# A change to a kernel

A Trainium2 kernel in raw Bass. Each change is traced through the code before it is run; then its result is given, and at the end why.

## The inputs

The reference program's inputs, by name, type and shape:

~~~text
x: float32 [8, 112, 256]
ctx_1024: float32 [8, 375, 256]
condB_tau: float32 [8]
fside_BxS2_0: float32 [8, 375]
condB_pt: float32 [8]
_lenS2: int32 [8]
L0_xcond_Wq: float32 [256, 256]
L0_xcond_bq: float32 [256]
L0_xcond_Wk: float32 [256, 256]
L0_xcond_bk: float32 [256]
L0_xcond_Wv: float32 [256, 256]
L0_xcond_bv: float32 [256]
L0_xcond_Wo: float32 [256, 256]
L0_xcond_bo: float32 [256]
L0_ffn_w1: float32 [1024, 256]
L0_ffn_conv_w: float32 [1024, 1, 3]
L0_ffn_conv_b: float32 [1024]
L0_ffn_w2: float32 [256, 1024]
L1_xcond_W_a: float32 [256, 256]
L1_xcond_W_c: float32 [256, 512]
L1_ffn_W1: float32 [8, 256, 1024]
L1_ffn_b1: float32 [8, 1024]
L1_ffn_W2: float32 [8, 1024, 256]
L1_ffn_b2: float32 [8, 256]
L1_ffn_Wr: float32 [256, 8]
L1_ffn_br: float32 [8]
~~~

## The kernel

This version passes the check below. Parts that the changes do not touch are left out, as marked.

~~~python
import concourse.bass as bass
from concourse import mybir
from contextlib import ExitStack, nullcontext
def pixart_block(nc, A, out):
    fp32 = mybir.dt.float32
    bf16 = mybir.dt.bfloat16
    i32 = mybir.dt.int32
    ALU = mybir.AluOpType
    ACT = mybir.ActivationFunctionType
    X = mybir.AxisListType.X
    B, T, D = A["x"].shape
    L = A["ctx_1024"].shape[1]
    NH, DK = 16, 16
    KT = 3
    LT = L // KT
    DC = D // 128
# ... lines 17 to 23 stand in the diff
    FB = F1 + D
# ... lines 25 to 31 left out
    MAGIC = 12582912.0
# ... lines 33 to 35 left out
    with ctx:
        def sb(name, shape, dt=fp32):
            return ctx.enter_context(nc.sbuf_tensor(name, shape, dt))
        def sem(name):
            return ctx.enter_context(nc.semaphore(name))
        def dram(name, shape, dt=fp32):
            return nc.dram_tensor(name, shape, dt).ap()
# ... lines 43 to 52 left out
        EW = DC * F1 + M1 * D
        W = sb("W", [128, NE, EW])
# ... lines 55 to 64 left out
        pexp = [carve(KT * HG * T).rearrange("p (k n) -> p k n", k=KT) for _ in range(2)]
        vaug = [carve(KT * NH * 32).rearrange("p (k h c) -> p k h c", k=KT, h=NH) for _ in range(2)]
# ... lines 67 to 79 stand in the diff
        WvT = sb("WvT", [128, DC, D])
# ... lines 81 to 97 stand in the diff
        expo = sb("expo", [128, 1])
# ... lines 99 to 108 left out
        def hb(rows, *dims, dt=fp32):
            n = 1
            for d in dims:
                n *= d
            words = n if dt == fp32 else (n + 1) // 2
            a = used[0]
            used[0] += words
            assert used[0] <= HOLD, used[0]
            v = hold[0:rows, a:a + words]
            if dt != fp32:
                v = v.bitcast(dt)
            if len(dims) == 2:
                v = v.rearrange("p (a b) -> p a b", a=dims[0])
# ... lines 122 to 128 stand in the diff
        qr = hb(128, DC, T)
# ... lines 130 to 136 left out
        xn = hb(T, D)
# ... lines 138 to 146 stand in the diff
        zero = hb(128, D + 1)
# ... lines 148 to 154 left out
        tT = hb(128, DC, T)
# ... lines 156 to 179 left out
        oh, m_d3, m_e3, base = (hb(T, B, NE) for _ in range(4))
# ... lines 181 to 188 left out
        tid = hb(128, 4).bitcast(i32)
# ... lines 190 to 196 stand in the diff
        nm = sb("nm", [T, 3, NH], bf16)
        nmT = sb("nmT", [3 * NH, T], bf16)
        bst = sb("bst", [T, 4, 6])
        mv = sb("mv", [T, 4, 2])
# ... lines 201 to 208 stand in the diff
        ps = ctx.enter_context(nc.psum_tensor("ps", [128, 8, 512], fp32))
        pS = [ps[:, i, :] for i in range(3)]
        pU = ps[:, 3, :]
        pO = ps[:, 4, :]
        pAB = ps[:, 5:7, :]
        pC = ps[:, 7, :]
# ... lines 215 to 217 left out
        alT_sb = sem("alT_sb")
# ... lines 219 to 250 stand in the diff
        dve_step = sem("dve_step")
# ... lines 252 to 267 left out
        idents = sem("idents")
# ... lines 269 to 293 left out
        ones_made = sem("ones_made")
# ... lines 295 to 303 left out
        q_written = sem("q_written")
# ... lines 305 to 310 stand in the diff
        sc_ps = sem("sc_ps")
# ... lines 312 to 314 left out
        t_ps = sem("t_ps")
# ... lines 316 to 326 stand in the diff
        prep_ps = sem("prep_ps")
# ... lines 328 to 363 left out
        def batch(f):
            def stage(b, *part):
                if 0 <= b < B:
                    f(b, *part)
            return stage
# ... lines 369 to 382 stand in the diff
                    rows(b)
            @batch
            def p_stackk(b):
# ... lines 386 to 395 left out
                sp.dma_start(kst[b % 2][KS:KD], d_delta[b].unsqueeze(1).to_broadcast([3, NH, L])).then_inc(kst_loaded, 16)
# ... lines 397 to 412 left out
            def u_cx(b):
                if b >= 1:
                    sp.wait_ge(c_ps, b)
                sp.dma_start(cx_t[:, :, :], A["ctx_1024"][b].rearrange("(k p) d -> p k d", p=LT)).then_inc(cxt_loaded, 16)
            @batch
            def u_mask(b):
# ... lines 419 to 423 left out
                sp.dma_start(msk[:, :, :], d_mask[b].partition_broadcast(T).rearrange("t (k l) -> t k l", k=3)).then_inc(msk_loaded, 16)
# ... lines 425 to 439 left out
            def w_eb(b):
                if b == 0:
# ... lines 442 to 444 left out
                    sp.wait_ge(filled, 4)
# ... lines 446 to 470 stand in the diff
                p_stackq(i + 1)
# ... lines 472 to 493 left out
        def _(pe):
            def mm(o, l, r, start, stop):
                return pe.matmul(o, lhsT=l, rhs=r, start=start, stop=stop, skip_group_check=True)
# ... lines 497 to 593 stand in the diff
                    for k in range(DC):
                        last = mm(pAB[:, 1, D + T * m:D + T * m + T], WqT[:, k, m, :], xn0T[:, k, :], k == 0, k == DC - 1)
                last.then_inc(q_ps, 1)
            @batch
            def a_scores(b, h):
# ... lines 599 to 601 left out
                if b >= 1 and h < 3:
                    pe.wait_ge(exp_done, KT * NG * b - 2 + h)
                if h >= 3:
                    pe.wait_ge(mx_done, NH * b + h - 2)
                mm(pS[h % 3][0:T, 0:L], qst[b % 2][0:KD, h, :], kst[b % 2][0:KD, h, :], True, True).then_inc(s_ps, 1)
            @batch
            def a_max(b):
# ... lines 609 to 611 left out
                tr(pOb[0:3 * NH, 0:T], nm[:, :, :].rearrange("p t h -> p (t h)"), idb).then_inc(nmT_ps, 1)
            @batch
            def a_scoresT(b, g):
                if g == 0:
                    pe.wait_ge(nm_loaded, 16 * (b + 1))
                for t in range(KT):
                    n = KT * g + t
                    if n >= 3:
                        pe.wait_ge(exp_done, KT * NG * b + n - 2)
# ... lines 621 to 625 left out
            def a_pv(b, g):
# ... lines 627 to 629 left out
                pe.wait_ge(exp_done, KT * NG * b + KT * (g + 1))
                for t in range(KT):
                    for j in range(HG):
                        last = mm(pO[32 * j:32 * j + 32, T * g:T * g + T], vaug[b % 2][0:LT, t, HG * g + j, :],
                                  pexp[g % 2][0:LT, t, T * j:T * j + T], t == 0, t == KT - 1)
                last.then_inc(pv_ps, 1)
# ... lines 636 to 643 stand in the diff
                    last = tr(pC[0:T, 128 * g:128 * g + 128], osb[:, T * g:T * g + T], idf)
# ... lines 645 to 658 left out
            def t_xqT(b):
                pe.wait_ge(xq_ready, b + 1)
                for k in range(DC):
                    tr(pCb[:, T * k:T * k + T], xq[:, 128 * k:128 * k + 128], idb)
# ... lines 663 to 668 stand in the diff
                for m in range(M0 // 2):
# ... lines 670 to 674 left out
            def t_amcT(b):
                pe.wait_ge(amc_ready, b + 1)
                tr(pC[0:T, 0:128], amc[:, :], idf).then_inc(amcT_ps, 1)
            @batch
            def t_dg2(b):
                pe.wait_ge(dg2_ready, b + 1)
                mm(pC[:, 128:128 + T], onesf[0:T, :], dg[:, :], True, True).then_inc(dg2_ps, 1)
# ... lines 682 to 688 left out
            def u_xn2T(b):
# ... lines 690 to 694 left out
                for k in range(DC):
                    last = tr(pU[:, T * k:T * k + T], xm[:, 128 * k:128 * k + 128], idf)
# ... lines 697 to 704 stand in the diff
                        last = mm(pU[:, T * m:T * m + T], Wa[:, k, 128 * m:128 * m + 128], xn2T[:, k, :], k == 0, k == DC - 1)
                last.then_inc(t_ps, 1)
            @batch
# ... lines 708 to 714 stand in the diff
                pe.wait_ge(al_ready, b + 1)
                for t in range(KT):
# ... lines 717 to 734 left out
            def u_router(b):
# ... lines 736 to 741 left out
                for k in range(DC):
                    last = mm(pU[0:T, 256:256 + NE], cT[:, k, :], Wr[:, k, :], k == 0, k == DC - 1)
# ... lines 744 to 752 stand in the diff
                a_pv(i - 2, 3)
# ... lines 754 to 764 left out
# ... lines 765 to 771 stand in the diff
                u_alT(i - 3)
# ... lines 773 to 779 stand in the diff
# ... lines 780 to 788 left out
# ... lines 789 to 798 stand in the diff
            mm(pC[0:T, 0:B * NE], tri[0:T, 0:T], ohb.rearrange("t b e -> t (b e)"), True, False)
# ... lines 800 to 862 left out
        def _(act):
            def copy(dst, src):
                return act.activation(dst, src, ACT.Copy)
            def load_expert(e):
                act.dma_start(W[:, e, 0:DC * F1].rearrange("p (k f) -> p k f", k=DC),
# ... lines 868 to 919 stand in the diff
# ... lines 920 to 930 left out
# ... lines 931 to 940 stand in the diff
            @batch
            def p_kf(b):
                if b == 0:
                    act.wait_ge(bk4_made, 1)
# ... lines 945 to 953 left out
                copy(kt3[:, :, 0, :], kf).then_inc(kh_made, 1)
            @batch
            def p_km(b):
                act.wait_ge(kr_made, b + 1)
                copy(kt3[:, :, 1, :], kr).then_inc(km_made, 1)
# ... lines 959 to 971 left out
            def p_qh(b):
# ... lines 973 to 975 left out
                copy(qt3[:, :, 0, :], qf[:, :, :]).then_inc(qh_made, 1)
            @batch
            def p_qm(b):
                act.wait_ge(qr_made, b + 1)
                copy(qt3[:, :, 1, :], qr[:, :, :]).then_inc(qm_made, 1)
            @batch
            def a_exp(b, g):
                for t in range(KT):
                    n = KT * g + t
                    act.wait_ge(st_ps, KT * NG * b + n + 1)
                    if b >= 1 or g >= 2:
                        act.wait_ge(pv_ps, NG * b + g - 1)
                    act.activation(pexp[g % 2][0:LT, t, :], pS[n % 3][0:LT, 0:HG * T], ACT.Exp).then_inc(exp_done, 1)
            @batch
            def t_osb(b):
# ... lines 991 to 993 left out
                copy(osb[:, :], pO[:, 0:HG * T]).then_inc(o_evac, 1)
            @batch
            def t_onT(b):
# ... lines 997 to 999 left out
                copy(onT[:, :, :], pC[:, 0:DC * T].rearrange("p (k t) -> p k t", k=DC)).then_inc(onT_sb, 1)
            @batch
            def t_xqT(b):
# ... lines 1003 to 1007 left out
                copy(xqT[:, :, :], pCb[:, 0:DC * T].rearrange("p (k t) -> p k t", k=DC))
# ... lines 1009 to 1016 stand in the diff
                for m in range(half * M0 // 2, (half + 1) * M0 // 2):
                    last = act.activation(yc[:, m, :], hs[:, m, 1:1 + T], ACT.Identity, bias=cb[:, m:m + 1], scale=cw[:, m, 1:2])
                last.then_inc(yc_done, 1)
            @batch
            def t_tanh(b, half):
                act.wait_ge(y_ready, 2 * b + half + 1)
# ... lines 1023 to 1027 left out
            def u_xn2T(b):
# ... lines 1029 to 1031 left out
                copy(xn2T[:, :, :], pU[:, 0:DC * T].rearrange("p (k t) -> p k t", k=DC)).then_inc(xn2T_sb, 1)
            @batch
            def u_t(b):
                act.wait_ge(t_ps, b + 1)
                if b >= 1:
                    act.wait_ge(sc_ps, b)
                copy(tT[:, :, :], pU[:, 0:DC * T].rearrange("p (k t) -> p k t", k=DC)).then_inc(t_sb, 1)
            @batch
            def u_e(b):
# ... lines 1041 to 1043 left out
                act.activation(al[:, :], scr, ACT.Exp, bias=tiny[:, 8:9], accum_out=tiny[:, 9:10]).then_inc(e_ready, 1)
            @batch
            def u_alT(b):
# ... lines 1047 to 1049 left out
                copy(alT[:, :, :], pU[0:LT, 0:KT * T].rearrange("p (k t) -> p k t", k=KT)).then_inc(alT_sb, 1)
            @batch
            def u_c(b):
# ... lines 1053 to 1055 left out
                copy(cT[:, :, :], pU[:, 0:DC * T].rearrange("p (k t) -> p k t", k=DC)).then_inc(c_sb, 1)
            @batch
            def u_thx(b):
# ... lines 1059 to 1061 left out
                act.activation(thx[:, :], pU[0:T, 0:D], ACT.Tanh).then_inc(thx_ready, 1)
            @batch
            def u_router(b):
                act.wait_ge(xn3T_ps, b + 1)
# ... lines 1066 to 1078 stand in the diff
                u_e(i - 3)
# ... lines 1080 to 1091 left out
# ... lines 1092 to 1103 stand in the diff
            act.wait_ge(sel_ready, 1)
            total = blocks(act)
            for j in range(NB):
                with filled_block(act, total, j):
                    for n in range(2):
# ... lines 1109 to 1111 left out
                        act.activation(hx[:, j % 2, 512 * n:512 * n + 512], ps[:, 2 * (j % 2) + n, :], ACT.Gelu)\
# ... lines 1113 to 1120 stand in the diff
            pool.memset(expo[:, :], -0.5).then_inc(ones_made, 1)
# ... lines 1122 to 1131 stand in the diff
            def w_fill(b, n):
# ... lines 1133 to 1147 left out
            def w_eb(b, n):
                if b == 0:
# ... lines 1150 to 1152 left out
                    if n == 1:
                        pool.wait_ge(eb_step, 1)
                        pool.tensor_tensor(ebn, ebn, eb3[:, 0, :], ALU.subtract).then_inc(eb_step, 1)
# ... lines 1156 to 1158 left out
                    if n == 3:
                        pool.wait_ge(eb_step, 3)
                        pool.tensor_tensor(eb3[:, 2, :], ebn, eb3[:, 1, :], ALU.subtract).then_inc(eb_made, 1)
# ... lines 1162 to 1167 left out
            def p_kr(b):
# ... lines 1169 to 1171 left out
                pool.tensor_tensor(kr, kf, kt3[:, :, 0, :], ALU.subtract).then_inc(kr_made, 1)
# ... lines 1173 to 1243 left out
        def _(dve):
            steps = [0]
            def step(ins):
                steps[0] += 1
                ins.then_inc(dve_step, 1)
                dve.wait_ge(dve_step, steps[0])
            def tt(o, a, b, op):
                return dve.tensor_tensor(o, a, b, op)
            def ts(o, a, s1, s2, op0, op1):
                return dve.tensor_scalar(o, a, s1, s2, op0, op1)
            dve.wait_ge(prep_loaded, 16)
            step(ts(prep8[:, 2, :], prep8[:, 0, :], 0.25, None, ALU.mult, ALU.bypass))
            step(dve.tensor_copy(prepb[:, 0, :], prep8[:, 2, :]))
# ... lines 1257 to 1268 stand in the diff
                    dve.wait_ge(win_loaded, 32)
# ... lines 1270 to 1278 left out
                    tt(prep8[:, 2, :], prep8[:, 2, :], prep8[:, 2, :], ALU.mult).then_inc(mask_made, 1)
            @batch
            def w_sum(b, i):
                if b == 0 and i < 2:
# ... lines 1283 to 1296 stand in the diff
                if b == 0:
                    if part == 0:
# ... lines 1299 to 1307 stand in the diff
                ts(ve[:, which:which + 1], mv[:, which, 1:2], EPS, None, ALU.add, ALU.bypass).then_inc(ln_in[which], 1)
# ... lines 1309 to 1319 left out
                ln(x0[b % 2][:, :], 0, b, xn0[:, :]).then_inc(xn0_ready, 1)
# ... lines 1321 to 1328 stand in the diff
                    last = ts(qf[:, m, :], pAB[:, 1, D + T * m:D + T * m + T], bq[:, m:m + 1], tau[:, b:b + 1],
                              ALU.add, ALU.mult)
                last.then_inc(q_evac, 1)
            @batch
            def a_max(b, h):
                dve.wait_ge(s_ps, NH * b + h + 1)
                dve.tensor_reduce(mx[:, h:h + 1], pS[h % 3][0:T, 0:L], X, ALU.max).then_inc(mx_done, 1)
            @batch
            def a_neg(b):
# ... lines 1338 to 1343 left out
                tt(nm[:, 2, :], nr[:, :], nm[:, 1, :], ALU.subtract).then_inc(nm_ready, 1)
# ... lines 1345 to 1352 left out
            def t_norm(b):
                dve.wait_ge(oT_ps, b + 1)
                heads = pC[0:T, :].rearrange("t (h c) -> t h c", h=NH)
                dve.reciprocal(rs[:, :], heads[:, :, DK:DK + 1].rearrange("t h o -> t (h o)")).then_inc(recip_done, 1)
# ... lines 1357 to 1359 left out
                tt(on[:, :].rearrange("t (h d) -> t h d", h=NH), heads[:, :, 0:DK],
                   rs[:, :].unsqueeze(2).to_broadcast([T, NH, DK]), ALU.mult).then_inc(on_ready, 1)
# ... lines 1362 to 1367 left out
            def t_x1(b):
                dve.wait_ge(oproj_ps, b + 1)
                dve.wait_ge(x0b_ready, b + 1)
                tt(x1[:, :], pC[0:T, 0:D], x0b[b % 2][:, :], ALU.add).then_inc(x1_done, 1)
                dve.wait_ge(x1_done, b + 1)
                ln_stats(x1[:, :], 1)
# ... lines 1374 to 1380 stand in the diff
                step(dve.tensor_reduce(tiny[:, 4:5], xn[:, :], X, ALU.max, apply_absolute_value=True))
# ... lines 1382 to 1386 left out
                ts(dg[:, :], idf[0:T, 0:T], tiny[:, 1:2], None, ALU.mult, ALU.bypass).then_inc(xq_ready, 1)
            @batch
            def t_h(b, half):
                dve.wait_ge(xqT_sb, b + 1)
                dve.wait_ge(h_ps, 2 * b + half + 1)
# ... lines 1392 to 1394 left out
                tt(hs[:, m0:m0 + M0 // 2, 1:1 + T], pC[:, 0:M0 // 2 * T].rearrange("p (m t) -> p m t", t=T),
                   stB[:, :].unsqueeze(1).to_broadcast([128, M0 // 2, T]), ALU.mult).then_inc(h_evac, 1)
            @batch
            def t_conv(b, half):
                dve.wait_ge(h_evac, 2 * b + half + 1)
                dve.wait_ge(yc_done, 2 * b + half + 1)
# ... lines 1401 to 1410 left out
            def t_silu(b, half):
                dve.wait_ge(th_ready, 2 * b + half + 1)
                ms = slice(half * M0 // 2, (half + 1) * M0 // 2)
                dve.scalar_tensor_tensor(th[:, ms, :], th[:, ms, :], 1.0, yc[:, ms, :], ALU.add, ALU.mult).then_inc(g_made, 1)
# ... lines 1415 to 1452 left out
            def u_sc(b):
                dve.wait_ge(sc_ps, b + 1)
# ... lines 1455 to 1460 left out
                ts(tiny[:, 8:9], tiny[:, 6:7], -1.0, None, ALU.mult, ALU.bypass).then_inc(sc_done, 1)
# ... lines 1462 to 1477 left out
            def u_lg(b):
                dve.wait_ge(r_ps, b + 1)
                tt(lgall[:, b, :], pU[0:T, 256:256 + NE], br_b[:, :], ALU.add).then_inc(lg_ready, 1)
            for i in range(-1, B + 3):
                t_x2(i - 3)
# ... lines 1483 to 1489 stand in the diff
                t_x1(i - 2)
# ... lines 1491 to 1498 left out
                u_al(i - 3)
# ... lines 1500 to 1506 stand in the diff
                    a_max(i - 1, n)
# ... lines 1508 to 1542 left out
            tt(m_d3, lgall[:, :, :], bc(m_g[:, 0, :]), ALU.subtract).then_inc(m_d, 1)
# ... lines 1544 to 1561 left out
            dve.tensor_copy(selx, sel.unsqueeze(2).to_broadcast([3 * NE, NB, 128])).then_inc(sel_ready, 1)
            def e_xT(j):
# ... lines 1564 to 1566 left out
                dve.tensor_copy(xsT[:, j % 2], pC[:, 0:D].rearrange("p (k t) -> p k t", k=DC)).then_inc(xT_sb, 1)
# ... lines 1568 to 1578 left out
            def e_y(j):
# ... lines 1580 to 1582 left out
                dve.scalar_tensor_tensor(ysb[:, j % 2, :], pO[:, 0:D], xsb[:, j % 4, XW - 2:XW - 1], xsb[:, j % 4, D:2 * D],
                                         ALU.mult, ALU.add).then_inc(y_sb, 1)
# ... lines 1585 to 1588 left out
            for j in range(NB):
# ... lines 1590 to 1592 left out
                with filled_block(dve, total, j):
# ... lines 1594 to 1603 stand in the diff
    from concourse import mybir as _mybir
    from concourse.bass_utils import run_bass_kernel_spmd as _run
    nc = _bacc.Bacc("TRN2", target_bir_lowering=False, num_devices=1)
    arrays, aps = {}, {}
    for name in _INS:
# ... lines 1609 to 1614 stand in the diff
    return r.results[0]["out_x"]
~~~

## The check

Each version is built for the chip and then run in the instruction-level simulator with its race detector on. The run must end, and the outputs must be finite and agree with the reference within bounds. A version can fail by a data race, a semaphore race, a deadlock, NaN or inf, wrong values, a read of memory that it has not written, or a refusal by the build. The simulator fills memory that was never written with NaN and refuses most reads of bytes that still belong to an earlier tile. The race detector takes semaphore waits and drains, with what follows from them, as order. Queue order serves between TensorE's matmuls and transposes, except in the row-tile case below; on another engine it does not order a compute instruction's write after an earlier compute instruction's read, whatever the distance. It also counts as data races, when nothing orders them, two engines on one PSUM bank and 32-partition quadrant, reads included; two matmuls from different row tiles of one tiling mode into one bank and quadrant; and two Pool instructions in which different Q7 cores both read or both write the same 16 partitions, the cores being counted from each operand's start partition. A wait on an engine's compute instruction covers its earlier compute instructions. Most reads of SBUF or PSUM bytes last written under another tensor's name are refused, padding included.

## Change 1, to the kernel above

~~~diff
--- before.py
+++ after.py
@@ -17,7 +17,7 @@
     HM = NH // DC
     HG = 4
     NG = NH // HG
-    F0 = A["L0_ffn_w1"].shape[0]
+    F0 = A["w1T"].shape[1] // DC
     M0 = F0 // 128
     NE, _, F1 = A["L1_ffn_W1"].shape
     M1 = F1 // 128
@@ -67,13 +67,8 @@
         kf = carve(DC * L).rearrange("p (m l) -> p m l", m=DC)
         kr = carve(DC * L).rearrange("p (m l) -> p m l", m=DC)
         kt3 = carve(3 * DC * L // 2).bitcast(bf16).rearrange("p (m t l) -> p m t l", t=3, m=DC)
-        st3 = W[:, NE - 1, :]
-        nat_qkv = st3[:, 0:3 * 512].rearrange("p (w m d) -> p w m d", w=3, m=DC)
-        nat_o = st3[:, 1536:2048].rearrange("p (m d) -> p m d", m=DC)
-        nat_c = st3[:, 2048:3072].rearrange("p (m d) -> p m d", m=DC)
         nat_f = [W[:, 2, i * 2048:(i + 1) * 2048] for i in range(2)]
         qw_a = [W[:, 1, i * 2048:(i + 1) * 2048] for i in range(2)]
-        qw_b = [W[:, 0, i * 1024:(i + 1) * 1024].bitcast(bf16) for i in range(2)]
         eb3 = W[0:NE, 0, 2048:2048 + 3 * FB // 2].bitcast(bf16).rearrange("e (t f) -> e t f", t=3)
         WqT = sb("WqT", [128, DC, DC, 128])
         WkT = sb("WkT", [128, DC, DC, 128])
@@ -81,17 +76,21 @@
         WoT = sb("WoT", [128, DC, D])
         WcT = sb("WcT", [128, 2 * DC, D])
         Wa = sb("Wa", [128, DC, D])
-        Wr = sb("Wr", [128, DC, NE])
         w1T = sb("w1T", [128, DC, F0], bf16)
         w2T = sb("w2T", [128, M0, D], bf16)
-        bq = sb("bq", [128, DC])
+        C_ID, C_BQ, C_BK, C_BV, C_CW, C_CB, C_WR, C_TAU, C_BO, C_BR, C_END = CONST_COLS
+        consts = sb("consts", [128, C_END])
+        idf = consts[:, C_ID:C_BQ]
+        bq = consts[:, C_BQ:C_BK]
+        bk = consts[:, C_BK:C_BV]
+        bv = consts[:, C_BV:C_CW]
+        cw = consts[:, C_CW:C_CB].rearrange("p (m j) -> p m j", j=3)
+        cb = consts[:, C_CB:C_WR]
+        Wr = consts[:, C_WR:C_TAU].rearrange("p (k e) -> p k e", e=NE)
+        tau = consts[:, C_TAU:C_BO]
+        bo_b = consts[0:T, C_BO:C_BR]
+        br_b = consts[0:T, C_BR:C_END]
         bk4 = sb("bk4", [128, DC])
-        bv = sb("bv", [128, DC])
-        bo_b = sb("bo_b", [T, D])
-        br_b = sb("br_b", [T, NE])
-        cw = sb("cw", [128, M0, 3])
-        cb = sb("cb", [128, M0])
-        idf = sb("idf", [128, 128])
         idb = sb("idb", [128, 128], bf16)
         onesf = sb("onesf", [128, 128])
         onesb = sb("onesb", [128, 128], bf16)
@@ -122,7 +121,6 @@
             if len(dims) == 3:
                 v = v.rearrange("p (a b c) -> p a b c", a=dims[0], b=dims[1])
             return v
-        cx = hb(LT, KT, D)
         xn0 = hb(T, D)
         xn0T = hb(128, DC, T)
         qf = hb(128, DC, T)
@@ -138,9 +136,9 @@
         xq = hb(T, D, dt=bf16)
         xqT = hb(128, DC, T, dt=bf16)
         amc = hb(128, T)
-        cxT = [None] * 3
-        for n in range(3):
-            cxT[(B + n) % 3] = hb(128, DC, L)
+        cxT = [None] * 4
+        for n in range(4):
+            cxT[(B + n) % 4] = hb(128, DC, L)
         FREE = used[0] - DC * L
         cx_t = hb(LT, KT, D)
         x2 = hb(T, D)
@@ -190,7 +188,6 @@
         selx = w1T[0:3 * NE, :, :].rearrange("p k f -> p (k f)")[:, 0:NB * 128].rearrange("p (j c) -> p j c", j=NB)
         ebt = w2T[0:3 * NE, :, :].rearrange("p m d -> p (m d)")[:, 0:FB]
         lgall = sb("lgall", [T, B, NE])
-        tau = sb("tau", [128, B])
         mx = sb("mx", [T, NH])
         rs = sb("rs", [T, NH])
         nr = sb("nr", [T, NH])
@@ -201,8 +198,6 @@
         ve = sb("ve", [T, 4])
         rstd = sb("rstd", [T, 4])
         tiny = sb("tiny", [T, 16])
-        brow = kf[0:1].rearrange("o m l -> o (m l)")[:, 0:2 * D].rearrange("o (w d) -> o w d", w=2)
-        bperm = kr[0:1].rearrange("o m l -> o (m l)")[:, 0:2 * D].rearrange("o (w d) -> o w d", w=2)
         mi = sb("mi", [T, B], i32)
         m_g = sb("m_g", [T, 8, B])
         tri = sb("tri", [T, T], bf16)[:, :]
@@ -219,32 +214,27 @@
         al_ready = sem("al_ready")
         amcT_ps = sem("amcT_ps")
         amc_ready = sem("amc_ready")
-        bias_loaded = sem("bias_loaded")
         qr_made = sem("qr_made")
         qm_made = sem("qm_made")
         qh_made = sem("qh_made")
         bo_made = sem("bo_made")
         wscl_made = sem("wscl_made")
         win_loaded = sem("win_loaded")
-        tr_w = sem("tr_w")
-        qkvT_sb = sem("qkvT_sb")
-        qkv_loaded = sem("qkv_loaded")
         mask_written = sem("mask_written")
         mask_made = sem("mask_made")
         f_loaded = sem("f_loaded")
         eb_step = sem("eb_step")
         delta_written = sem("delta_written")
         delta_made = sem("delta_made")
-        co_loaded = sem("co_loaded")
         bk4_made = sem("bk4_made")
-        bperm_made = sem("bperm_made")
         c_ps = sem("c_ps")
         c_sb = sem("c_sb")
         cnt_ps = sem("cnt_ps")
         const_loaded = sem("const_loaded")
-        cxT_ps = sem("cxT_ps")
-        cxT_sb = sem("cxT_sb")
-        cx_loaded = sem("cx_loaded")
+        cxT_loaded = [sem(f"cxT_loaded{i}") for i in range(4)]
+        wk_loaded = sem("wk_loaded")
+        wqv_loaded = sem("wqv_loaded")
+        wlate_loaded = sem("wlate_loaded")
         cxt_loaded = sem("cxt_loaded")
         dg2_ps = sem("dg2_ps")
         dg2_ready = sem("dg2_ready")
@@ -305,6 +295,7 @@
         qst_loaded = sem("qst_loaded")
         qt3_ready = sem("qt3_ready")
         quant = sem("quant")
+        qclip = sem("qclip")
         r_ps = sem("r_ps")
         s_ps = sem("s_ps")
         sc_done = sem("sc_done")
@@ -316,11 +307,9 @@
         t_sb = sem("t_sb")
         th_ready = sem("th_ready")
         thx_ready = sem("thx_ready")
-        tr_qkv = sem("tr_qkv")
         filled = sem("filled")
         v_evac = sem("v_evac")
         v_ps = sem("v_ps")
-        w_evac = sem("w_evac")
         w_loaded = sem("w_loaded")
         wc_ps = sem("wc_ps")
         wsum_made = sem("wsum_made")
@@ -369,14 +358,17 @@
         @block.sync
         def _(sp):
             def rows(b):
-                if b >= 1:
-                    sp.wait_ge(cxT_ps, b)
-                sp.dma_start(cx[:, :, :], A["ctx_1024"][b].rearrange("(k p) d -> p k d", p=LT)).then_inc(cx_loaded, 16)
                 if b >= 2:
                     sp.wait_ge(x0b_ready, b - 1)
                 if b >= 1:
                     sp.wait_ge(xn0_ready, b)
                 sp.dma_start(x0[b % 2][:, :], A["x"][b]).then_inc(x_loaded, 16)
+            @batch
+            def p_ctx(b):
+                if b >= 4:
+                    sp.wait_ge(v_ps, b - 3)
+                    sp.wait_ge(sc_ps, b - 3)
+                sp.dma_start(cxT[b % 4][:, :, :], A["ctxT"][b]).then_inc(cxT_loaded[b % 4], 16)
             @batch
             def p_rows(b):
                 if b > 0:
@@ -446,25 +438,27 @@
                     n = NB * XW // (D + 1)
                     sp.dma_start(d_xs.rearrange("(p j) w -> p (j w)", p=128).rearrange("p (n w) -> p n w", n=n),
                                  zero.unsqueeze(1).to_broadcast([128, n, D + 1])).then_inc(zeroed, 16)
+            rows(0)
+            p_ctx(0)
+            sp.dma_start(WkT[:, :, :, :], A["WkT"]).then_inc(wk_loaded, 16)
             sp.dma_start(prep8[:, 0, :], A["fside_BxS2_0"]).then_inc(prep_loaded, 16)
-            for i, n in ((1, "Wk"), (0, "Wq"), (2, "Wv")):
-                sp.dma_start(nat_qkv[:, i], A[f"L0_xcond_{n}"].rearrange("(m p) d -> p m d", p=128)).then_inc(qkv_loaded, 16)
-            rows(0)
             sp.dma_start(prepc[:, 0:1], A["condB_pt"].unsqueeze(1)).then_inc(win_loaded, 16)
             sp.dma_start(prepi[:, :], A["_lenS2"].unsqueeze(1)).then_inc(win_loaded, 16)
-            sp.dma_start(nat_f[0].rearrange("p (m d) -> p m d", m=M0), A["L0_ffn_w1"].rearrange("(m p) d -> p m d", p=128)).then_inc(f_loaded, 16)
-            sp.dma_start(nat_f[1].rearrange("p (m d) -> p m d", m=DC), A["L0_ffn_w2"].rearrange("(m p) d -> p m d", p=128)).then_inc(f_loaded, 16)
-            sp.dma_start(nat_o, A["L0_xcond_Wo"].rearrange("(m p) d -> p m d", p=128)).then_inc(co_loaded, 16)
-            sp.dma_start(nat_c, A["L1_xcond_W_c"].rearrange("(m p) d -> p m d", p=128)).then_inc(co_loaded, 16)
+            for i, n in enumerate(("w1T", "w2T")):
+                sp.dma_start(nat_f[i], A[n]).then_inc(f_loaded, 16)
             sp.wait_ge(delta_made, 1)
             sp.dma_start(d_delta, prepb[:, :, :]).then_inc(delta_written, 16)
             sp.wait_ge(delta_written, 16)
             sp.wait_ge(filled, 2)
             for i in range(-1, B + 3):
+                if i < 2:
+                    p_ctx(i + 2)
                 w_eb(i)
                 p_rows(i + 2)
                 u_mask(i - 1)
                 a_stack(i)
+                if i >= 3:
+                    p_ctx(i + 1)
                 p_stackk(i + 1)
                 u_store(i - 2)
                 w_mask(i + 1)
@@ -497,97 +491,49 @@
             def tr(o, i, ident):
                 n = i.shape[0]
                 return pe.transpose(o, i, ident[0:n, 0:n])
-            pe.wait_ge(idents, 1)
-            pe.wait_ge(qkv_loaded, 16 * 3)
-            for w in (1, 0, 2):
-                for m in range(DC):
-                    for k in range(DC):
-                        a = (k * DC + m) * 128
-                        last = tr(ps[:, w, a:a + 128], nat_qkv[:, w, m, k * 128:k * 128 + 128], idf)
-                last.then_inc(tr_qkv, 1)
-            pe.wait_ge(bperm_made, 1)
-            for w in range(2):
-                for m in range(DC):
-                    last = mm(pO[:, 2 * w + m:2 * w + m + 1], bperm[0:1, w, 128 * m:128 * m + 128], onesf[0:1, 0:1],
-                              True, True)
-            last.then_inc(prep_ps, 1)
             @batch
             def w_sum(b):
                 if b == 0:
+                    pe.wait_ge(ones_made, 1)
                     pe.wait_ge(wsum_made, 2)
                     mm(pU[:, 0:2], onesf[:, :], wsum[:, :], True, True).then_inc(prep_ps, 1)
             @batch
             def w_bo(b):
                 if b == 0:
-                    pe.wait_ge(const_loaded, 16 * 8)
-                    pe.wait_ge(w_evac, 7)
+                    pe.wait_ge(wlate_loaded, 16 * 3)
                     for k in range(DC):
                         last = mm(pU[0:T, 0:D], bv[:, k:k + 1].to_broadcast([128, T]), WoT[:, k, :], k == 0, k == DC - 1)
                     last.then_inc(prep_ps, 1)
             @batch
-            def w_tr(b, n):
-                if b == 0:
-                    bank = (pC, pU)[n % 2]
-                    bankb = bank.bitcast(bf16)
-                    if n == 0:
-                        pe.wait_ge(co_loaded, 32)
-                    if n == 1:
-                        pe.wait_ge(wscl_made, 1)
-                    if n >= 2:
-                        pe.wait_ge(w_evac, n - 1)
-                    if n == 3:
-                        pe.wait_ge(quant, 1)
-                    if n == 5:
-                        pe.wait_ge(quant, 2)
-                    for m in range(DC):
-                        if n < 2:
-                            for k in range(2):
-                                last = tr(bank[:, k * D + m * 128:k * D + m * 128 + 128],
-                                          nat_c[:, m, (2 * n + k) * 128:(2 * n + k) * 128 + 128], idf)
-                        elif n == 2:
-                            for k in range(DC):
-                                last = tr(bank[:, k * D + m * 128:k * D + m * 128 + 128], nat_o[:, m, k * 128:k * 128 + 128], idf)
-                        elif n < 5:
-                            for t in range(m * M0 // 2, (m + 1) * M0 // 2):
-                                a = t * D + (n - 3) * 128
-                                last = tr(bankb[:, t * 128:t * 128 + 128], qw_b[0][:, a:a + 128], idb)
-                        else:
-                            for t in range(4):
-                                a = m * F0 + (4 * (n - 5) + t) * 128
-                                last = tr(bankb[:, t * D + m * 128:t * D + m * 128 + 128], qw_b[1][:, a:a + 128], idb)
-                    last.then_inc(tr_w, 1)
-            @batch
             def p_cxT(b):
                 if b == 0:
-                    pe.wait_ge(qkvT_sb, 3)
-                    pe.wait_ge(bk4_made, 1)
-                pe.wait_ge(cx_loaded, 16 * (b + 1))
+                    pe.wait_ge(const_loaded, 16)
                 if b >= 1:
                     pe.wait_ge(q_evac, b)
                 if b >= 1:
                     pe.wait_ge(v_evac, b)
-                for k in range(DC):
-                    for t in range(KT):
-                        last = tr(pAB[:, k, LT * t:LT * t + LT], cx[:, t, 128 * k:128 * k + 128], idf)
-                last.then_inc(cxT_ps, 1)
                 pe.wait_ge(xn0_ready, b + 1)
                 for k in range(DC):
                     last = tr(pAB[:, k, 384:384 + T], xn0[:, 128 * k:128 * k + 128], idf)
                 last.then_inc(xn0T_ps, 1)
             @batch
             def p_k(b):
-                pe.wait_ge(cxT_sb, b + 1)
+                if b == 0:
+                    pe.wait_ge(wk_loaded, 16)
+                pe.wait_ge(cxT_loaded[b % 4], 16 * (b // 4 + 1))
                 pe.wait_ge(xn0T_sb, b + 1)
                 for m in range(DC):
                     for k in range(DC):
-                        last = mm(pAB[:, m, 0:L], WkT[:, k, m, :], cxT[b % 3][:, k, :], k == 0, k == DC - 1)
+                        last = mm(pAB[:, m, 0:L], WkT[:, k, m, :], cxT[b % 4][:, k, :], k == 0, k == DC - 1)
                 last.then_inc(k_ps, 1)
             @batch
             def p_vq(b):
+                if b == 0:
+                    pe.wait_ge(wqv_loaded, 32)
                 pe.wait_ge(k_evac, b + 1)
                 for t in range(KT):
                     for k in range(DC):
-                        last = mm(pAB[0:LT, t // 2, (t % 2) * D:(t % 2) * D + D], cxT[b % 3][:, k, LT * t:LT * t + LT],
+                        last = mm(pAB[0:LT, t // 2, (t % 2) * D:(t % 2) * D + D], cxT[b % 4][:, k, LT * t:LT * t + LT],
                                   WvT[:, k, :], k == 0, k == DC - 1)
                 last.then_inc(v_ps, 1)
                 for m in range(DC):
@@ -636,8 +582,6 @@
             @batch
             def t_oT(b):
                 pe.wait_ge(o_evac, b + 1)
-                if b == 0:
-                    pe.wait_ge(w_evac, 7)
                 if b >= 1:
                     pe.wait_ge(x2_ready, b)
                 for g in range(NG):
@@ -663,6 +607,8 @@
                 mm(pC[:, 128:128 + T], onesf[0:T, :], dg[:, :], True, True).then_inc(xqT_ps, 1)
             @batch
             def t_h(b, half):
+                if b == 0 and half == 0:
+                    pe.wait_ge(quant, 2)
                 pe.wait_ge(xqT_sb, b + 1)
                 if b >= 1 or half:
                     pe.wait_ge(h_evac, 2 * b + half)
@@ -697,8 +643,6 @@
                 last.then_inc(xn2T_ps, 1)
             @batch
             def u_t(b):
-                if b == 0:
-                    pe.wait_ge(const_loaded, 16 * 8)
                 pe.wait_ge(xn2T_sb, b + 1)
                 for m in range(DC):
                     for k in range(DC):
@@ -708,7 +652,7 @@
             def u_sc(b):
                 pe.wait_ge(t_sb, b + 1)
                 for k in range(DC):
-                    last = mm(pU[0:T, 0:L], tT[:, k, :], cxT[b % 3][:, k, :], k == 0, k == DC - 1)
+                    last = mm(pU[0:T, 0:L], tT[:, k, :], cxT[b % 4][:, k, :], k == 0, k == DC - 1)
                 last.then_inc(sc_ps, 1)
             @batch
             def u_alT(b):
@@ -744,9 +688,7 @@
                 last.then_inc(r_ps, 1)
             for i in range(-1, B + 3):
                 t_down(i - 3)
-                w_tr(i - 1, 5)
                 a_scoresT(i - 2, 3)
-                w_tr(i - 1, 6)
                 p_cxT(i)
                 a_pv(i - 2, 2)
                 u_xn2T(i - 3)
@@ -765,7 +707,6 @@
                 w_sum(i)
                 for n in range(4, 8):
                     a_scores(i - 1, n)
-                w_tr(i, 0)
                 p_vq(i)
                 a_scores(i - 1, 8)
                 t_xqT(i - 2)
@@ -773,7 +714,6 @@
                 a_scores(i - 1, 9)
                 a_scores(i - 1, 10)
                 t_h(i - 2, 0)
-                w_tr(i, 1)
                 for n in range(11, 14):
                     a_scores(i - 1, n)
                 t_h(i - 2, 1)
@@ -789,10 +729,7 @@
                 a_scoresT(i - 1, 2)
                 t_dg2(i - 2)
                 a_pv(i - 1, 1)
-                w_tr(i, 2)
                 u_router(i - 3)
-                w_tr(i, 3)
-                w_tr(i, 4)
             pe.wait_ge(filled, 1)
             pe.wait_ge(m_oh, 1)
             pe.wait_ge(x2_ready, B)
@@ -868,52 +805,30 @@
                               A["L1_ffn_W1"][e].rearrange("(k p) f -> p k f", p=128)).then_inc(w_loaded, 16)
                 act.dma_start(W[:, e, DC * F1:EW].rearrange("p (m d) -> p m d", m=M1),
                               A["L1_ffn_W2"][e].rearrange("(m p) d -> p m d", p=128)).then_inc(w_loaded, 16)
+            act.dma_start(consts[:, :], A["consts"]).then_inc(const_loaded, 16)
             for i, (n, cols) in enumerate((("L1_ffn_b1", slice(0, F1)), ("L1_ffn_b2", slice(F1, FB)))):
                 act.dma_start(ebn[:, cols], A[n]).then_inc(eb_loaded, 16)
-            act.dma_start(brow[0:1, 0], A["L0_xcond_bq"].unsqueeze(0)).then_inc(bias_loaded, 16)
-            act.dma_start(brow[0:1, 1], A["L0_xcond_bk"].unsqueeze(0)).then_inc(bias_loaded, 16)
-            for n, (w, dst) in enumerate(((1, WkT), (0, WqT))):
-                act.wait_ge(tr_qkv, n + 1)
-                for k in range(DC):
-                    last = copy(dst[:, k, :, :].rearrange("p m (d h) -> p m d h", h=HM),
-                                ps[:, w, k * D:k * D + D].rearrange("p (m h d) -> p m d h", m=DC, h=HM))
-                last.then_inc(qkvT_sb, 1)
-            act.wait_ge(tr_qkv, 3)
-            copy(WvT[:, :, :].rearrange("p k d -> p (k d)"), ps[:, 2, :]).then_inc(qkvT_sb, 1)
-            act.dma_start(tau[:, :], A["condB_tau"].partition_broadcast(128)).then_inc(const_loaded, 16)
-            act.dma_start(bv[:, :], A["L0_xcond_bv"].rearrange("(k p) -> p k", p=128),
-                          allow_slow_non_contiguous=True).then_inc(const_loaded, 16)
-            act.dma_start(bo_b[:, :], A["L0_xcond_bo"].partition_broadcast(T)).then_inc(const_loaded, 16)
-            act.dma_start(br_b[:, :], A["L1_ffn_br"].partition_broadcast(T)).then_inc(const_loaded, 16)
-            act.dma_start(cw[:, :, :], A["L0_ffn_conv_w"].rearrange("(m p) o j -> p m (o j)", p=128)).then_inc(const_loaded, 16)
-            act.dma_start(cb[:, :], A["L0_ffn_conv_b"].rearrange("(m p) -> p m", p=128),
-                          allow_slow_non_contiguous=True).then_inc(const_loaded, 16)
-            act.dma_start(Wa[:, :, :], A["L1_xcond_W_a"].rearrange("(m p) d -> p m d", p=128)).then_inc(const_loaded, 16)
-            act.dma_start(Wr[:, :, :], A["L1_ffn_Wr"].rearrange("(m p) d -> p m d", p=128)).then_inc(const_loaded, 16)
+            act.dma_start(WqT[:, :, :, :], A["WqT"]).then_inc(wqv_loaded, 16)
+            act.dma_start(WvT[:, :, :], A["WvT"]).then_inc(wqv_loaded, 16)
+            act.dma_start(WoT[:, :, :], A["WoT"]).then_inc(wlate_loaded, 16)
+            act.dma_start(WcT[:, :, :], A["WcT"]).then_inc(wlate_loaded, 16)
+            act.dma_start(Wa[:, :, :], A["L1_xcond_W_a"].rearrange("(m p) d -> p m d", p=128)).then_inc(wlate_loaded, 16)
             @batch
             def w_gauss(b):
                 if b == 0:
                     act.wait_ge(mask_made, 1)
                     act.activation(prep8[:, 5, :], prep8[:, 2, :], ACT.Exp, scale=-1.0 / 128.0).then_inc(gauss_made, 1)
             @batch
-            def w_sb(b, n):
-                if b == 0:
-                    act.wait_ge(tr_w, n + 1)
-                    bank = (pC, pU)[n % 2]
-                    if n < 2:
-                        dst = WcT[:, 2 * n:2 * n + 2, :].rearrange("p k d -> p (k d)")
-                    elif n == 2:
-                        dst = WoT[:, :, :].rearrange("p k d -> p (k d)")
-                    elif n < 5:
-                        dst = w1T[:, n - 3, :]
-                    else:
-                        dst = w2T[:, 4 * (n - 5):4 * (n - 5) + 4, :].rearrange("p m d -> p (m d)")
-                    copy(dst, bank if n < 3 else bank.bitcast(bf16)).then_inc(w_evac, 1)
+            def w_cast(b, n):
+                if b == 0:
+                    act.wait_ge(qclip, n + 1)
+                    dst = (w1T[:, :, :].rearrange("p k f -> p (k f)"), w2T[:, :, :].rearrange("p m d -> p (m d)"))[n]
+                    act.activation(dst, qw_a[n], ACT.Copy, bias=-MAGIC).then_inc(quant, 1)
             @batch
             def w_early(b):
                 if b < 3:
                     if b == 0:
-                        act.wait_ge(w_evac, 7)
+                        act.wait_ge(quant, 2)
                         act.wait_ge(eb_written, 16)
                     load_expert(b)
             @batch
@@ -931,10 +846,6 @@
             @batch
             def p_cxT(b):
                 act.wait_ge(xn0T_ps, b + 1)
-                if b >= 3:
-                    act.wait_ge(v_ps, b - 2)
-                    act.wait_ge(sc_ps, b - 2)
-                copy(cxT[b % 3][:, :, :], pAB[:, :, 0:L]).then_inc(cxT_sb, 1)
                 if b >= 1:
                     act.wait_ge(q_ps, b)
                 copy(xn0T[:, :, :], pAB[:, :, 384:384 + T]).then_inc(xn0T_sb, 1)
@@ -1009,8 +920,6 @@
                 copy(stB[:, :], pC[:, 128:128 + T]).then_inc(xqT_sb, 1)
             @batch
             def t_center(b, half):
-                if b == 0 and half == 0:
-                    act.wait_ge(const_loaded, 16 * 8)
                 act.wait_ge(h_evac, 2 * b + half + 1)
                 if b >= 1:
                     act.wait_ge(g_made, 2 * b)
@@ -1066,13 +975,11 @@
                 copy(cT[:, :, :], pU[:, 0:DC * T].rearrange("p (k t) -> p k t", k=DC)).then_inc(xn3T_sb, 1)
             for i in range(-1, B + 3):
                 t_osb(i - 2)
-                w_sb(i - 1, 2)
+                w_cast(i - 1, 0)
                 u_t(i - 3)
                 t_onT(i - 2)
-                for n in range(3, 6):
-                    w_sb(i - 1, n)
                 w_last(i - 3)
-                w_sb(i - 1, 6)
+                w_cast(i - 1, 1)
                 w_early(i - 2)
                 w_late(i - 2)
                 p_cxT(i)
@@ -1092,12 +999,10 @@
                 a_exp(i - 1, 1)
                 p_v(i)
                 p_qh(i)
-                w_sb(i, 0)
                 u_router(i - 3)
                 p_qm(i)
                 a_exp(i - 1, 2)
                 a_exp(i - 1, 3)
-                w_sb(i, 1)
                 u_xn2T(i - 2)
             act.wait_ge(m_d, 1)
             act.activation(m_e3, m_d3, ACT.Exp).then_inc(m_e, 1)
@@ -1113,8 +1018,6 @@
                            .then_inc(gelu_done, 1)
         @block.gpsimd
         def _(pool):
-            pool.memset(idf[:, :], 0.0)
-            pool.memset(idb[:, :], 0.0)
             pool.memset(onesf[:, :], 1.0)
             pool.memset(onesb[:, :], 1.0)
             pool.memset(tri, 1.0)
@@ -1122,10 +1025,6 @@
             pool.iota(prep8[:, 1, :], [[1, L]], base=0, channel_multiplier=0, allow_small_or_imprecise_dtypes=True)\
                 .then_inc(iota_made, 1)
             pool.wait_ge(ones_made, 1)
-            for m in (idf, idb):
-                last = pool.affine_select(out=m[:, :], in_=m[:, :], compare_op=ALU.not_equal, fill=1.0, base=0,
-                                          pattern=[[-1, 128]], channel_multiplier=1)
-            last.then_inc(idents, 1)
             pool.affine_select(out=tri, in_=tri, compare_op=ALU.is_gt, fill=0.0, base=0,
                                pattern=[[1, T]], channel_multiplier=-1).then_inc(filled, 1)
             @batch
@@ -1257,12 +1156,9 @@
             step(tt(prep8[:, 2, :], prep8[:, 2, :], prepb[:, 0, :], ALU.subtract))
             step(dve.tensor_copy(prepb[:, 1, :], prep8[:, 2, :]))
             tt(prepb[:, 2, :], prep8[:, 2, :], prepb[:, 1, :], ALU.subtract).then_inc(delta_made, 1)
-            dve.wait_ge(bias_loaded, 32)
-            dve.tensor_copy(bperm[0:1, :, :].rearrange("o w (m d h) -> o (w m) d h", m=DC, h=HM),
-                            brow[0:1, :, :].rearrange("o w (m h d) -> o (w m) d h", m=DC, h=HM)).then_inc(bperm_made, 1)
-            dve.wait_ge(prep_ps, 1)
-            dve.tensor_copy(bq[:, :], pO[:, 0:2])
-            ts(bk4[:, :], pO[:, 2:4], 0.25, None, ALU.mult, ALU.bypass).then_inc(bk4_made, 1)
+            dve.wait_ge(const_loaded, 16)
+            dve.tensor_copy(idb[:, :], idf).then_inc(idents, 1)
+            ts(bk4[:, :], bk, 0.25, None, ALU.mult, ALU.bypass).then_inc(bk4_made, 1)
             @batch
             def w_mask(b):
                 if b == 0:
@@ -1283,14 +1179,13 @@
                     dve.wait_ge(f_loaded, 32)
                     dve.tensor_reduce(wsum[:, i:i + 1], nat_f[i], X, ALU.add, apply_absolute_value=True).then_inc(wsum_made, 1)
                 if b == 0 and i == 2:
-                    dve.wait_ge(prep_ps, 2)
+                    dve.wait_ge(prep_ps, 1)
                     step(ts(wscl[:, 0, :], pU[:, 0:2], 1.0 / (F0 * D), 1e-5, ALU.mult, ALU.max))
                     dve.reciprocal(wscl[:, 1, :], wscl[:, 0, :]).then_inc(wscl_made, 1)
             @batch
             def w_bo(b):
                 if b == 0:
-                    dve.wait_ge(const_loaded, 16 * 8)
-                    dve.wait_ge(prep_ps, 3)
+                    dve.wait_ge(prep_ps, 2)
                     tt(bo_b[:, :], bo_b[:, :], pU[0:T, 0:D], ALU.add).then_inc(bo_made, 1)
             @batch
             def w_quant(b, i, part):
@@ -1299,9 +1194,7 @@
                         dve.wait_ge(wscl_made, 1)
                         step(ts(qw_a[i], nat_f[i], wscl[:, 1, i:i + 1], MAGIC, ALU.mult, ALU.add))
                     if part == 1:
-                        step(ts(qw_a[i], qw_a[i], MAGIC, 1.0, ALU.subtract, ALU.min))
-                    if part == 2:
-                        ts(qw_b[i], qw_a[i], -1.0, None, ALU.max, ALU.bypass).then_inc(quant, 1)
+                        ts(qw_a[i], qw_a[i], MAGIC + 1.0, MAGIC - 1.0, ALU.min, ALU.max).then_inc(qclip, 1)
             def ln_stats(x, which):
                 step(dve.bn_stats(bst[:, which, :], x))
                 step(dve.bn_aggr(mv[:, which, :], bst[:, which, :]))
@@ -1321,8 +1214,6 @@
             @batch
             def p_q(b):
                 dve.wait_ge(q_ps, b + 1)
-                if b == 0:
-                    dve.wait_ge(const_loaded, 16 * 8)
                 if b >= 1:
                     dve.wait_ge(qr_made, b)
                 for m in range(DC):
@@ -1374,7 +1265,6 @@
             @batch
             def t_xq(b):
                 if b == 0:
-                    dve.wait_ge(w_evac, 7)
                     dve.memset(hs[:, :, 0:1], 0.0)
                     dve.memset(hs[:, :, T + 1:T + 2], 0.0)
                 step(ln(x1[:, :], 1, b, xn[:, :]))
@@ -1483,7 +1373,6 @@
                 u_stats(i - 3)
                 u_ln(i - 3)
                 t_norm(i - 2)
-                w_quant(i - 1, 1, 2)
                 u_sc(i - 3)
                 for n in range(0, 3):
                     a_max(i - 1, n)
@@ -1500,7 +1389,6 @@
                 for n in range(6, 10):
                     a_max(i - 1, n)
                 w_quant(i, 0, 1)
-                w_quant(i, 0, 2)
                 a_max(i - 1, 10)
                 t_h(i - 2, 0)
                 for n in range(11, 14):
@@ -1594,10 +1482,8 @@
                     e_tokens(j)
                     e_hT(j)
                     e_y(j)
-_INS = ['x', 'ctx_1024', 'condB_tau', 'fside_BxS2_0', 'condB_pt', '_lenS2', 'L0_xcond_Wq', 'L0_xcond_bq', 'L0_xcond_Wk',
-        'L0_xcond_bk', 'L0_xcond_Wv', 'L0_xcond_bv', 'L0_xcond_Wo', 'L0_xcond_bo', 'L0_ffn_w1', 'L0_ffn_conv_w',
-        'L0_ffn_conv_b', 'L0_ffn_w2', 'L1_xcond_W_a', 'L1_xcond_W_c', 'L1_ffn_W1', 'L1_ffn_b1', 'L1_ffn_W2', 'L1_ffn_b2',
-        'L1_ffn_Wr', 'L1_ffn_br']
+CONST_COLS = (0, 128, 130, 132, 134, 158, 166, 182, 190, 446, 454)
+_INS = ['x', 'ctx_1024', 'fside_BxS2_0', 'condB_pt', '_lenS2', 'L1_xcond_W_a', 'L1_ffn_W1', 'L1_ffn_b1', 'L1_ffn_W2', 'L1_ffn_b2']
 def kernel(**inputs):
     import numpy as _np
     import concourse.bacc as _bacc
@@ -1609,6 +1495,25 @@
         a = _np.ascontiguousarray(inputs[name])
         arrays[f"in_{name}"] = a
         aps[name] = nc.dram_tensor(f"in_{name}", a.shape, _mybir.dt.from_np(a.dtype), kind="ExternalInput").ap()
+    f = {n: _np.asarray(a) for n, a in inputs.items()}
+    def heads(a):
+        return a.reshape(2, 8, 16, -1).transpose(0, 2, 1, 3).reshape(256, -1)
+    def chunks(a):
+        return a.reshape(-1, 128, a.shape[-1]).transpose(1, 0, 2)
+    cols = [_np.eye(128, dtype=_np.float32), chunks(heads(f["L0_xcond_bq"])), chunks(heads(f["L0_xcond_bk"])),
+            chunks(f["L0_xcond_bv"].reshape(-1, 1)), chunks(f["L0_ffn_conv_w"].reshape(1024, 3)),
+            chunks(f["L0_ffn_conv_b"].reshape(-1, 1)), chunks(f["L1_ffn_Wr"]), _np.tile(f["condB_tau"], (128, 1)),
+            _np.tile(f["L0_xcond_bo"], (128, 1)), _np.tile(f["L1_ffn_br"], (128, 1))]
+    laid = {"consts": _np.concatenate([c.reshape(128, -1) for c in cols], axis=1),
+            "WqT": chunks(heads(f["L0_xcond_Wq"]).T).reshape(128, 2, 2, 128),
+            "WkT": chunks(heads(f["L0_xcond_Wk"]).T).reshape(128, 2, 2, 128),
+            "WvT": chunks(f["L0_xcond_Wv"].T), "WoT": chunks(f["L0_xcond_Wo"].T), "WcT": chunks(f["L1_xcond_W_c"].T),
+            "w1T": chunks(f["L0_ffn_w1"].T).reshape(128, -1), "w2T": chunks(f["L0_ffn_w2"].T).reshape(128, -1),
+            "ctxT": f["ctx_1024"].transpose(0, 2, 1).reshape(8, 2, 128, 375).transpose(0, 2, 1, 3)}
+    for name, a in laid.items():
+        a = _np.ascontiguousarray(a)
+        arrays[f"in_{name}"] = a
+        aps[name] = nc.dram_tensor(f"in_{name}", a.shape, _mybir.dt.from_np(a.dtype), kind="ExternalInput").ap()
     out = nc.dram_tensor("out_x", inputs["x"].shape, _mybir.dt.float32, kind="ExternalOutput").ap()
     pixart_block(nc, aps, out)
     r = _run(nc, [arrays], core_ids=[0])
~~~

### Trace

1. The hunks in diff order.
 - F0 comes from `w1T`; the `nat_qkv`, `nat_o`, `nat_c` and `qw_b` views go.
 - Small constants become slices of one tensor `consts` [128, 454].
 - `cx` goes from the hold; `cxT` grows from 3 to 4 slots.
 - `tau`, `brow` and `bperm` go.
 - Semaphores: the `cxT_loaded` list, `wk_loaded`, `wqv_loaded`, `wlate_loaded` and `qclip` come; `w_evac`, `tr_w`, `cxT_sb` and others go.
 - SP: new stage `p_ctx`, new weight loads, new calls in the loop.
 - PE: weight and context transposes removed; waits moved in `w_sum`, `w_bo`, `p_cxT`, `p_k`, `p_vq`, `t_oT`, `t_h`, `u_t`.
 - ACT: constant and weight loads, `w_cast` in place of `w_sb`, shorter `p_cxT`.
 - Pool: identities no longer built. DVE: `idb`, `bk4`, two-part `w_quant`.
 - Host: arrays laid out in numpy.

2. Are the host layouts right? The columns are 128 + 2 + 2 + 2 + 24 + 8 + 16 + 8 + 256 + 8 = 454, matching `CONST_COLS`. The old copy put rows (m h d) in order (m d h) with h = 8, d = 16; `reshape(2, 8, 16, -1).transpose(0, 2, 1, 3)` gives that order. `chunks(Wv.T)[p, k, d]` is Wv[d, 128k+p], as the transposes gave. `w1T` is [128, 2048], so F0 = 2048 // 2 = 1024. `ctxT[b]` is [128, 2, 375], the shape of a slot. The values agree.

3. Does the hold grow past HOLD? `cx` took 3*256 = 768 words and the fourth slot takes 2*375 = 750, so use falls by 18. The last slot allocated was (8+2)%3 = 1 = 7%3; now it is (8+3)%4 = 3 = 7%4. FREE still marks batch 7's slot. The overlays after it are left out.

4. Is the quantisation the same? `w_quant` part 1 clips to MAGIC ± 1 in fp32; `w_cast` adds `bias=-MAGIC` in a Copy and writes bf16 values -1, 0, 1. The Trainium skill gives ACTIVATE as func(scale * in + bias) with an immediate bias. ACT waits `qclip` n+1, PE waits `quant` 2 before `t_h(0, 0)`, and `load_expert` waits `quant` 2 before overwriting W[:, 1]. Those accesses are ordered.

5. Are the identities and ones ready? `idf` arrives with `const_loaded`, which PE awaits at `p_cxT(0)` and DVE before `idb`. PE's transposes with `idb` follow `xq_ready` or an nm result, and DVE increments both after `idb`. PE awaits `ones_made` before `onesf`. DVE awaits `prep_ps` 1, then 2, matching the two remaining increments.

6. Does `w_bo` overwrite bank pU while DVE reads it for `wscl`? Its old `w_evac` 7 wait could only be met in PE's trip i = 1, since ACT ran `w_sb(i - 1, 6)` there. In that trip `p_cxT(1)` awaits `q_evac` 1, and scores from head 3 await `mx_done`, a DVE step of trip 1. The exact call is left out; nothing printed shows a conflict.

7. Can a slot be overwritten early? `p_ctx(4)` waits `v_ps` 1 and `sc_ps` 1, the last readers of batch 0 in slot 0. The semaphore is per slot, and batch 4 brings it to 32, which `p_k(4)` awaits as 16*(4//4+1) = 32. The ring is guarded.

8. When does SP issue those loads? Before the loop comes `p_ctx(0)`. Trips -1, 0 and 1 run `p_ctx(i + 2)`: batches 1, 2, 3. Trip 2 runs none. Trips 3 to 6 run `p_ctx(i + 1)`: batches 4, 5, 6, 7, each after `a_stack(i)`. So batch 4 is issued only after SP passes `a_stack(3)`.

9. What does `a_stack(3)` wait for? Its body is left out. Its place shows in the neighbours: SP's trip i runs `p_stackk(i + 1)`, whose K parts ACT, in its trip i+1, and Pool make, and `u_store(i - 2)`, whose batch finishes in engine trip i+1. SP's trip i therefore serves engine trip i+1. PE's `a_scoresT(b)` awaits `nm_loaded` 16*(b+1), a DMA increment carrying `nmT` into the stacked operand, and `a_stack` is the attention stage on SP that fits it. For batch 3 that data needs `a_max(3)` on PE.

10. When does PE reach `a_max(3)`? Engine trip 4 begins with `p_cxT(4)`, then scores of batch 3. The printed order is scores 4 to 7, `p_vq(4)`, then `a_scores(i - 1, 8)` up to head 15. `p_vq(4)` awaits `k_evac` 5, the evacuation of `p_k(4)`, so `p_k(4)` comes earlier on the same queue. `p_k(4)` awaits `cxT_loaded[0]` at 32; the value is 16 from batch 0.

11. Does the circle close? PE stands at `p_k(4)` for the load of batch 4. SP stands at `a_stack(3)` for the negated maxima of batch 3. DVE forms them after `mx_done` of all 16 heads, and heads 8 to 15 are behind `p_k(4)` on PE. SP runs its queue in order, so `p_ctx(4)` stays behind that wait. Could another increment free it? `cxT_loaded[0]` is raised only by `p_ctx(0)` and `p_ctx(4)`. Before the change the context load sat in `rows(b)`, called by `p_rows(i + 2)` a trip earlier and ahead of `a_stack`. The circle does not depend on timing.

12. Is an earlier stop likelier? Batches 0 to 3 load ahead with no reuse wait, and `w_early` needs only `quant` 2 and `eb_written`. Trips up to 3 show nothing that fails. The one doubt is the unseen body of `a_stack`. The forecast is a deadlock at `p_k(4)`, certain on every schedule if that stage carries the maxima as its neighbours indicate; the possible pU overlap ranks well below it.

Verdict before the run: it deadlocks (chance of passing: 13 in 100).

### Result

The version deadlocked.

~~~text
DeadlockException: Deadlock detected!
simulate(): machine quiescent with 17 timeline(s) still parked — deadlock:
  core 0 I-1117: parked on SemWait { wait: SyncWait { sync_type: semaphore, id: 122, ant_name: Some("cxT_loaded0"), wait_mode: sem_ge_imm, wait_value: Some(32), wait_reg: None }, receive_overhead_ns: 12 }
  core 0 I-177: parked on SemWait { wait: SyncWait { sync_type: semaphore, id: 208, ant_name: Some("x0b_ready"), wait_mode: sem_ge_imm, wait_value: Some(4), wait_reg: None }, receive_overhead_ns: 0 }
  core 0 I-4628: parked on SemWait { wait: SyncWait { sync_type: semaphore, id: 152, ant_name: Some("k_ps"), wait_mode: sem_ge_imm, wait_value: Some(5), wait_reg: None }, receive_overhead_ns: 4 }
  core 0 I-5430: parked on SemWait { wait: SyncWait { sync_type: semaphore, id: 154, ant_name: Some("kh_made"), wait_mode: sem_ge_imm, wait_value: Some(5), wait_reg: None }, receive_overhead_ns: 8 }
  core 0 I-6169: parked on SemWait { wait: SyncWait { sync_type: semaphore, id: 191, ant_name: Some("s_ps"), wait_mode: sem_ge_imm, wait_value: Some(52), wait_reg: None }, receive_overhead_ns: 7 }
[cut]
~~~

## Trying a fix

PE waits in `p_k(4)` for `cxT_loaded0` 32, as step 10 found. SP waits for `x0b_ready` 4, which is `rows(5)` in `p_rows(i + 2)` of trip 3. That is ahead of `a_stack(3)`, where step 11 put SP. ACT waits for `k_ps` 5, Pool likely for `kh_made` 5, DVE for `s_ps` 52, which is head 3 of batch 3. The increment of `x0b_ready` is not printed; it likely stands behind one of these. The call `p_ctx(i + 1)` issues batch 4 only after SP has passed `rows(5)`. The message is cut. With the load kept on SP and the other stages left as they are, a repair must issue the load of batch b before `rows(b + 1)`, so in SP trip b - 2. After `a_stack(i)` the scores of batch 2 are likely complete, and `sc_ps` 1 with them. Batches 5 to 7 carry the same slip and need the same shift.

~~~diff
--- before.py
+++ after.py
@@ -458,6 +458,6 @@
                 u_mask(i - 1)
                 a_stack(i)
-                if i >= 3:
-                    p_ctx(i + 1)
+                if i >= 2:
+                    p_ctx(i + 2)
                 p_stackk(i + 1)
                 u_store(i - 2)
~~~

Trips -1 to 1 still load batches 1 to 3, and trips 2 to 5 now load 4 to 7, once each, before `p_rows` of the next trip. `u_alT(i - 3)` precedes `a_scores(i - 1, 9)` on PE, so `u_sc(0)` is issued before heads 9 to 15 of batch 2, and the wait for `sc_ps` 1 closes no new circle. The deadlock may have hidden a fault in the left-out hold overlays or on pU; that is the remaining risk. Chance of passing: 80 in 100.

The patched version passed the check.

The run confirms the moved load, though not on a chip. The patch cures the fault; the change stays whole. "so in SP trip b - 2" is false: ahead of `p_rows(i + 2)` in trip b - 1 also precedes `rows(b + 1)`, a place the code shows and this run did not test. With B = 8, `p_rows(8)` issues nothing, so for batch 7 the ground "before `rows(b + 1)`" does not apply; its load still stood behind `a_stack(6)`. The blocker of `x0b_ready`, and what `a_stack(2)` waits for, were guessed from left-out lines.

## Why change 1 failed

The rule comes from the code and the message: a load that others need must not follow, on an in-order queue, a wait that depends on it. Before the change the context load was issued in `rows(b)` ahead of that stage's `x0b_ready` wait, for batch 4 in trip 2. A chip would hang too (not run): the Trainium skill lists an unsatisfiable set of semaphore waits as a cause of hangs.

The trace in hindsight. The forecast was right, but with the wrong SP wait. Step 8 decided it, by placing `p_ctx(4)` late in trip 3.

Step 11 is false in "SP stands at `a_stack(3)`": SP is parked in `p_rows(5)`, before `a_stack(3)`. Step 10 is false in "Engine trip 4 begins with `p_cxT(4)`": the PE loop begins with `t_down(i - 3)`.

Step 9 rested on the left-out body of `a_stack`; no run shows whether that stage would also block, since the patched version issues batch 4 before `a_stack(3)`. The slot arithmetic of step 10 is confirmed. The pU accesses of steps 6 and 12 are unchanged in the patched version, and its run raised no race; a pass alone is no proof for a chip.

To carry over. When a prefetch is moved on an in-order queue, list every wait ahead of its new place, including those inside earlier stage calls, and ask whether any depends on the data being fetched.
